# A change to a kernel

A Trainium2 kernel in Tile for eight cores. Each change is traced through the code before it is run; then its result is given, and at the end why.

## The inputs

From the reference program:

~~~python
kernel_name = 'mk_adaln_d1_jaxref_r4_85f897'
~~~

The reference program's inputs, by name, type and shape, before any split over the cores:

~~~text
L0_attn_x: bfloat16 [1, 2048, 1024]
L0_attn_Wq: bfloat16 [1024, 1024]
L0_attn_Wk: bfloat16 [1024, 256]
L0_attn_Wv: bfloat16 [1024, 256]
L0_attn_Wo: bfloat16 [1024, 1024]
L0_ffn_route_w: bfloat16 [8, 1024]
L0_ffn_A: bfloat16 [8, 16, 1024]
L0_ffn_Bw: bfloat16 [8, 1024, 16]
L0_c: bfloat16 [1, 1024]
L0_wmod: bfloat16 [1024, 6144]
~~~

## The kernel

This version passes the check below.

~~~python
from contextlib import ExitStack
import numpy as np
import concourse.bass as bass
from concourse import mybir
F32 = mybir.dt.float32
BF = mybir.dt.bfloat16
FP16 = mybir.dt.float16
U32 = mybir.dt.uint32
I32 = mybir.dt.int32
L_LO, L_HI, V_HI = 1e-32, 1e36, 100.0
ACT = mybir.ActivationFunctionType
ALU = mybir.AluOpType
AX = mybir.AxisListType
ET = mybir.EngineType
PSUM = bass.MemoryType.PSUM
GROUPS = [list(range(8))]
MESH = ("core_a", "core_b", "hbm")
SCALE = 1.0 / float(np.sqrt(32.0))
STAND = 3.4 / (0.7978845608 * 32.0)
NC = 8
CT = 256
TK = 32
def input_shard_spec():
    return {
        "L0_attn_Wq": (None, MESH),
        "L0_attn_Wk": (None, MESH),
        "L0_attn_Wv": (None, MESH),
    }
def _tables():
    import ml_dtypes
    bf = ml_dtypes.bfloat16
    inv = (1.0 / 500000.0 ** (np.arange(0, 32, 2, dtype=np.float32) / 32)).astype(np.float32)
    fr = np.outer(np.arange(2048, dtype=np.float32), inv).astype(np.float32)
    c, s = np.cos(fr), np.sin(fr)
    cc = np.concatenate([c, c], 1).reshape(16, 128, 32).transpose(1, 0, 2)
    ss = np.concatenate([s, s], 1).reshape(16, 128, 32).transpose(1, 0, 2)
    rope = np.stack([cc, ss], 2).reshape(128, 16 * 2 * 32).astype(np.float16)
    eye = np.eye(128, dtype=np.float32)
    i = np.arange(128)
    pm = 0.25 * np.concatenate([i[:, None] // 4 == i[None, :] // 4, i[:, None] % 32 == i[None, :] % 32], 1)
    pm = np.ascontiguousarray(pm).astype(np.float32)
    iota = np.tile(np.arange(8, dtype=np.float32), (128, 1))
    f32c = np.ascontiguousarray(np.concatenate([eye, iota], 1)).astype(np.float32)
    km = np.where(i[None, :] < i[:, None], -1e30, 0.0)
    bfc = np.concatenate([km, eye, km.T], 1).astype(bf)
    return dict(rope=rope, pm=pm, f32c=f32c, bfc=bfc, eyeh=eye.astype(np.float16))
def kernel(tc, ins, outs):
    nc = tc.nc
    tb = {k: nc.inline_tensor(v, name="k_" + k) for k, v in _tables().items()}
    with ExitStack() as st:
        _body(tc, nc, ins, outs[0], tb, st)
def _after(tc, inst, dep):
    tc.add_manual_dep(inst.ins, dep.ins.name, mybir.DependencyInfo(
        mybir.DependencyClass.Sync, mybir.DependencyReason.DATA), reason="order")
def _body(tc, nc, ins, out, tb, st):
    x = ins["L0_attn_x"]
    cst = st.enter_context(tc.sbuf_pool(name="cst", bufs=1))
    big = st.enter_context(tc.sbuf_pool(name="big", bufs=1))
    wk = st.enter_context(tc.sbuf_pool(name="wk", bufs=3))
    ppool = st.enter_context(tc.sbuf_pool(name="pp", bufs=6))
    ps_s = st.enter_context(tc.tile_pool(name="ps_s", bufs=2, space=PSUM))
    ps_v = st.enter_context(tc.tile_pool(name="ps_v", bufs=1, space=PSUM))
    ps_m = st.enter_context(tc.tile_pool(name="ps_m", bufs=3, space=PSUM))
    def mm(shape, dt, name):
        return ps_m.tile(shape, dt, tag="mm", name=name)
    hold = [0]
    def take():
        while hold[0] >= 2:
            yield -1
        hold[0] += 1
    def free():
        hold[0] -= 1
    startup = ExitStack()
    startup.enter_context(tc.manual_schedule(engines={ET.PE, ET.Activation, ET.DVE, ET.Pool, ET.SP}))
    nc.scalar.preload_act_table_set("natural_log_exp_and_others")
    pid = nc.sync.partition_id()
    cb_ = cst.tile([128, 8], BF, name="c_in")
    nc.scalar.dma_start(out=cb_[:], in_=ins["L0_c"][0, :].rearrange("(p k) -> p k", k=8))
    pmt = cst.tile([128, 2, 128], F32, name="pmt")
    nc.scalar.dma_start(out=pmt[:].rearrange("p a b -> p (a b)"), in_=tb["pm"][:, :])
    idh = cst.tile([128, 128], FP16, name="idh")
    nc.scalar.dma_start(out=idh[:], in_=tb["eyeh"][:, :])
    wm = big.tile([128, 6, 8, 128], BF, name="wm")
    wmv = ins["L0_wmod"].rearrange("(p k) (m c) -> p k m c", k=8, m=6)
    def load_wm(m):
        return nc.sync.dma_start(out=wm[:, m], in_=wmv[:, :, m, bass.ds(pid * 128, 128)])
    xo = big.tile([128, NC, 256], BF, name="xo")
    xv = x[0].rearrange("(c s) (h d) -> h s c d", c=NC, h=4)
    xa = big.tile([128, NC, 256], BF, name="xa")
    xav = x[0].rearrange("(c r t) (h f) -> r (t h) c f", c=NC, r=8, h=4)
    def load_xa(a, b):
        return nc.sync.dma_start(out=xa[:, a:b, :], in_=xav[bass.ds(pid, 1), :, a:b, :].rearrange("o p c f -> (o p) c f"))
    load_xa(0, 1)
    load_wm(1)
    load_wm(0)
    wqkv = big.tile([128, 8, 192], BF, name="wqkv")
    nc.sync.dma_start(out=wqkv[:, :, 0:128], in_=ins["L0_attn_Wq"].rearrange("(k p) n -> p k n", p=128))
    nc.sync.dma_start(out=wqkv[:, :, 128:160], in_=ins["L0_attn_Wk"].rearrange("(k p) n -> p k n", p=128))
    nc.sync.dma_start(out=wqkv[:, :, 160:192], in_=ins["L0_attn_Wv"].rearrange("(k p) n -> p k n", p=128))
    rope = cst.tile([128, 16, 2, 32], FP16, name="rope")
    nc.sync.dma_start(out=rope[:].rearrange("p t a d -> p (t a d)"), in_=tb["rope"][:, :])
    fc = cst.tile([128, 136], F32, name="fc")
    bfc = cst.tile([128, 384], BF, name="bfc")
    nc.sync.dma_start(out=bfc[:], in_=tb["bfc"][:, :])
    def late0(dep):
        _after(tc, load_xa(1, 4), dep)
        _after(tc, nc.sync.dma_start(out=fc[:], in_=tb["f32c"][:, :]), dep)
        _after(tc, load_xa(4, 8), dep)
    eyef, iota8 = fc[:, 0:128], fc[:, 128:136]
    kmask, idb, qmask = bfc[:, 0:128], bfc[:, 128:256], bfc[:, 256:384]
    wo = big.tile([128, 8, 1024], BF, name="wo")
    an = big.tile([128, 1024], BF, name="an")
    rn = big.tile([8, 1024], BF, name="rn")
    bwn = big.tile([128, 8, 8, 16], BF, name="bwn")
    def late1(dep):
        for m in (2, 4, 3, 5):
            _after(tc, load_wm(m), dep)
        _after(tc, nc.sync.dma_start(out=an[:], in_=ins["L0_ffn_A"].rearrange("e r d -> (e r) d")), dep)
        _after(tc, nc.sync.dma_start(out=rn[:], in_=ins["L0_ffn_route_w"][:, :]), dep)
    def late2(dep):
        for h in range(4):
            _after(tc, nc.sync.dma_start(out=xo[32 * h:32 * h + 32, :, :], in_=xv[h, bass.ds(pid * TK, TK), :, :]), dep)
        wov = ins["L0_attn_Wo"].rearrange("(k p) n -> p k n", p=128)
        bwv = ins["L0_ffn_Bw"].rearrange("e (j p) r -> p e j r", p=128)
        for k in range(8):
            _after(tc, nc.sync.dma_start(out=bwn[:, k], in_=bwv[:, k]), dep)
        for k in range(8):
            _after(tc, nc.sync.dma_start(out=wo[:, k], in_=wov[:, k]), dep)
    q4s = [big.tile([128, 2, 4, 64], FP16, name=f"q4_{c}") for c in range(NC)]
    k4s = [big.tile([128, 2, 2, 64], FP16, name=f"k4_{c}") for c in range(NC)]
    V = big.tile([128, 16, 33], BF, name="V")
    ones = cst.tile([128, 128], F32, name="ones")
    onesh = cst.tile([128, 128], FP16, name="onesh")
    half = cst.tile([128, 2], F32, name="half")
    Lst = cst.tile([128, NC, 8], F32, name="Lst")
    nc.gpsimd.memset(half[:, 0:1], -0.5)
    nc.gpsimd.memset(half[:, 1:2], 0.5)
    nc.gpsimd.memset(onesh[:], 0.0)
    nc.gpsimd.memset(onesh[0:1, :], 1.0)
    wb = cst.tile([128, 192], FP16, name="wb")
    nc.gpsimd.memset(wb[:], 0.0)
    ab = cst.tile([128, 144], FP16, name="ab")
    nc.gpsimd.memset(ab[:], 0.0)
    nc.gpsimd.memset(V[:, :, 32:33], 1.0)
    nc.gpsimd.memset(ones[:], 1.0)
    def init_qk(c):
        nc.gpsimd.memset(q4s[c][:, :, :, 32:64], 0.0)
        nc.gpsimd.memset(k4s[c][:, :, :, 32:33], 1.0)
        nc.gpsimd.memset(k4s[c][:, :, :, 33:64], 0.0)
    kT2 = big.tile([128, 2, 2048], FP16, name="kT2")
    nc.vector.memset(kT2[64:128, 0, :], 0.0)
    nc.vector.memset(kT2[0:64, 1, :], 0.0)
    for c in range(NC):
        init_qk(c)
    scs = cst.tile([128, 8, 3], BF, name="scs")
    def silu_c():
        cf = cst.tile([128, 8], F32, name="cf")
        nc.vector.tensor_copy(cf[:], cb_[:])
        ce = cst.tile([128, 8], F32, name="ce")
        nc.scalar.activation(ce[:], cf[:], ACT.Exp, scale=-1.0)
        yield
        nc.vector.tensor_scalar(ce[:], ce[:], 1.0, None, op0=ALU.add)
        nc.vector.reciprocal(ce[:], ce[:])
        nc.vector.tensor_tensor(cf[:], cf[:], ce[:], op=ALU.mult)
        res = cst.tile([128, 8], F32, name="res")
        nc.vector.tensor_copy(scs[:, :, 0], cf[:])
        nc.vector.tensor_tensor(res[:], cf[:], scs[:, :, 0], op=ALU.subtract)
        yield
        nc.vector.tensor_copy(scs[:, :, 1], res[:])
        nc.vector.tensor_tensor(res[:], res[:], scs[:, :, 1], op=ALU.subtract)
        nc.vector.tensor_copy(scs[:, :, 2], res[:])
        yield
    def mods(ms, tag, out_m):
        n = len(ms)
        pm = mm([128, n, 3], F32, "pm" + tag)
        for i, m in enumerate(ms):
            for k in range(8):
                nc.tensor.matmul(pm[:, i, :], lhsT=wm[:, m, k, :], rhs=scs[:, k, :],
                                 start=(k == 0), stop=(k == 7))
        if tag == "a":
            yield
        mod1 = cst.tile([128, n], F32, name="mod1" + tag)
        red = nc.vector.tensor_reduce(mod1[:], pm[:], axis=AX.X, op=ALU.add)
        if tag == "a":
            late0(red)
        mod = cst.tile([128, 8, n], F32, name="mod" + tag)
        with tc.collective(replica_groups=GROUPS, shared_outs=[mod[:]], sems=1, stream="m" + tag) as cc:
            (recv,) = cc.sems
            inc = cc.remote_dma_broadcast_einops(mod[:], mod1[:], remote_sem=recv, repeat="R p f -> S p R f")
            cc.wait_inc(recv, inc, acquire=[mod[:]])
        out_m.update({m: mod[:, :, i] for i, m in enumerate(ms)})
        yield 0
    def ln_stats(srcs, tag, w):
        n = len(srcs)
        st6 = wk.tile([128, n, 6], F32, tag="st6" + tag, name="st6" + tag)
        mv = wk.tile([128, 2, n], F32, tag="mv" + tag, name="mv" + tag)
        for i, src in enumerate(srcs):
            nc.vector.bn_stats(st6[:, i, :], src)
            nc.vector.bn_aggr(mv[:, :, i], st6[:, i, :])
        return mv
    def ln_mean(mv, tag, w):
        n = mv.shape[2]
        sq = wk.tile([128, n], F32, tag="sq" + tag, name="sq" + tag)
        nc.vector.tensor_tensor(sq[:], mv[:, 0, :], mv[:, 0, :], op=ALU.mult)
        nc.vector.tensor_tensor(mv[:, 1, :], mv[:, 1, :], sq[:], op=ALU.add)
        pl = mm([128, 2, n], F32, "pl")
        nc.tensor.matmul(pl[:].rearrange("p a n -> p (a n)"), lhsT=pmt[:, w, :], rhs=mv[:].rearrange("p a n -> p (a n)"),
                         start=True, stop=True)
        ms = wk.tile([128, 2, n], F32, tag="ms" + tag, name="ms" + tag)
        nc.vector.tensor_copy(ms[:], pl[:])
        d = wk.tile([128, n], F32, tag="d" + tag, name="d" + tag)
        nc.vector.tensor_tensor(d[:], ms[:, 0, :], ms[:, 0, :], op=ALU.mult)
        nc.vector.tensor_tensor(d[:], ms[:, 1, :], d[:], op=ALU.subtract)
        nc.vector.tensor_scalar(d[:], d[:], 0.0, 1e-5, op0=ALU.max, op1=ALU.add)
        return ms, d
    def ln_rstd(ms, d, tag, w):
        n = d.shape[1]
        rs = wk.tile([128, n], F32, tag="rs" + tag, name="rs" + tag)
        nc.gpsimd.tensor_tensor(rs[:], d[:], half[:, 0:1].to_broadcast([128, n]), op=ALU.pow)
        return rs
    def xhat(src, ms, rs, i, tag, eng=None):
        xh = wk.tile([128, 256], FP16, tag="xh" + tag, name="xh" + tag, bufs=8 if tag == "1" else 2)
        (eng or nc.vector).tensor_scalar(xh[:], src, ms[:, 0, i:i + 1], rs[:, i:i + 1], op0=ALU.subtract, op1=ALU.mult)
        return xh
    def xh_transposed(xh, dst, order, act=False):
        pt = mm([128, 2, 128], FP16, "pth")
        for k in range(2):
            nc.tensor.transpose(pt[:, k, :], xh[:, k * 128:(k + 1) * 128], idh[:])
        (nc.scalar.copy if act else nc.vector.tensor_copy)(dst.rearrange("p (h k) t -> p k h t", h=4),
                              pt[:].rearrange("p k (%s) -> p k h t" % order, h=4))
    gathered = set()
    hTg = [big.tile([128, 8, 8, TK], FP16, name=f"hTg{c}") for c in range(NC)]
    hown = [big.tile([128, 8, TK], FP16, name=f"hown{c}") for c in range(NC)]
    def send_h(c):
        g = hTg[c]
        with tc.collective(replica_groups=GROUPS, shared_outs=[g[:]], sems=1, stream=f"h{c % 2}") as cc:
            (recv,) = cc.sems
            inc = cc.remote_dma_broadcast_einops(g[:], hown[c][:], remote_sem=recv, repeat="R p k t -> S p k R t")
            cc.wait_inc(recv, inc, acquire=[g[:]])
        gathered.add(c)
    def ln1(cs, send=True):
        n = len(cs)
        t = "n%d" % n
        st6 = wk.tile([128, n, 6], F32, tag="st6" + t, name="st6" + t)
        mv = wk.tile([128, 2, n], F32, tag="mv" + t, name="mv" + t)
        for i, c in enumerate(cs):
            nc.vector.bn_stats(st6[:, i, :], xa[:, c, :])
            nc.vector.bn_aggr(mv[:, :, i], st6[:, i, :])
            yield 1
        ms, d = ln_mean(mv, t, 0)
        yield 2
        rs = ln_rstd(ms, d, t, 0)
        yield 2
        if cs[0] == 4:
            nb = wk.tile([128, n], F32, tag="nb", name="nb")
            nc.vector.scalar_tensor_tensor(nb[:], ms[:, 0, :], -1.0, rs[:], op0=ALU.mult, op1=ALU.mult)
            xhs = []
            for i, c in enumerate(cs):
                xh = wk.tile([128, 256], FP16, tag="xh1", name="xh1", bufs=8)
                nc.scalar.activation(xh[:], xa[:, c, :], ACT.Identity, scale=rs[:, i:i + 1], bias=nb[:, i:i + 1])
                xhs.append(xh)
                yield 1
        else:
            xhs = [xhat(xa[:, c, :], ms, rs, i, "1") for i, c in enumerate(cs)]
        yield 2
        for i, c in enumerate(cs):
            xh_transposed(xhs[i], hown[c][:], "t h", cs[0] == 4)
            if send:
                send_h(c)
            yield 1
    P = {}
    M2 = {}
    def prep_post():
        def gate(raw, name):
            sg = cst.tile([128, 8], F32, name=name + "_s")
            nc.vector.tensor_scalar(sg[:], raw, 0.0, 2.0, op0=ALU.is_ge, op1=ALU.mult)
            mg = cst.tile([128, 8], F32, name=name + "_m")
            nc.vector.tensor_scalar(mg[:], raw, -1.0, None, op0=ALU.mult)
            nc.vector.tensor_tensor(mg[:], mg[:], raw, op=ALU.max)
            nc.vector.tensor_scalar(mg[:], mg[:], 0.25, None, op0=ALU.max)
            nc.vector.tensor_scalar(sg[:], sg[:], -1.0, None, op0=ALU.add)
            nc.vector.tensor_tensor(mg[:], mg[:], sg[:], op=ALU.mult)
            return mg
        arr = big.tile([128, 8, 136], BF, name="arr")
        pa = mm([128, 8, 128], BF, "pa")
        for k in range(8):
            nc.tensor.transpose(pa[:, k, :], an[:, k * 128:(k + 1) * 128], idb)
        nc.scalar.copy(arr[:, :, 0:128], pa[:])
        yield 1
        pr = mm([128, 8, 8], BF, "pr")
        for k in range(8):
            nc.tensor.transpose(pr[:, k, :], rn[:, k * 128:(k + 1) * 128], idb[0:8, 0:8])
        nc.vector.tensor_copy(arr[:, :, 128:136], pr[:])
        yield 2
        ga = gate(M2[2], "ga")
        gab = big.tile([128, 256], F32, name="gab")
        yield from take()
        pg = mm([128, 256], F32, "pg")
        for h in range(4):
            dg = wk.tile([128, 2, 128], F32, tag="dg", name="dg")
            for k in range(2):
                nc.scalar.activation(dg[:, k, :], eyef, ACT.Copy, scale=ga[:, h * 2 + k:h * 2 + k + 1])
            yield 2
            nc.tensor.matmul(pg[32 * h:32 * h + 32, :], lhsT=ones[:, 0:32], rhs=dg[:].rearrange("p a b -> p (a b)"),
                             start=True, stop=True, tile_position=(0, 32 * h), skip_group_check=True)
        nc.vector.tensor_copy(gab[:], pg[:])
        free()
        yield 1
        cb1 = cst.tile([128, 8], F32, name="cb1")
        nc.vector.tensor_scalar(cb1[:], M2[4], 1.0, None, op0=ALU.add)
        sbh = cst.tile([128, 8], FP16, name="sbh")
        nc.vector.tensor_copy(sbh[:], M2[3])
        ar = big.tile([128, 8, 144], FP16, name="ar")
        rf = wk.tile([128, 8, 8], F32, tag="rf", name="rf")
        nc.vector.tensor_tensor(rf[:], arr[:, :, 128:136], cb1[:].unsqueeze(2).to_broadcast([128, 8, 8]), op=ALU.mult)
        nc.vector.tensor_copy(ar[:, :, 128:136], rf[:])
        nc.vector.tensor_tensor(ar[:, :, 136:144], rf[:], ar[:, :, 128:136], op=ALU.subtract)
        for k in range(8):
            if k % 2:
                nc.scalar.activation(ar[:, k, 0:128], arr[:, k, 0:128], ACT.Copy, scale=cb1[:, k:k + 1])
            else:
                nc.vector.tensor_scalar(ar[:, k, 0:128], arr[:, k, 0:128], cb1[:, k:k + 1], None, op0=ALU.mult)
            if k % 2 == 1:
                yield 1
        yield 1
        pb_ = mm([1, 136], F32, "pbias")
        for k in range(8):
            nc.tensor.matmul(pb_[:], lhsT=sbh[:, k:k + 1], rhs=arr[:, k, :], start=(k == 0), stop=(k == 7))
        abf = cst.tile([1, 136], F32, name="abf")
        nc.vector.tensor_copy(abf[:], pb_[:])
        nc.vector.tensor_copy(ab[0:1, 0:136], abf[:])
        nc.vector.tensor_tensor(ab[0:1, 136:144], abf[:, 128:136], ab[0:1, 128:136], op=ALU.subtract)
        yield 1
        gb = gate(M2[5], "gb")
        bwr = big.tile([128, 8, 8, 16], BF, name="bwr")
        for j in range(8):
            nc.vector.tensor_scalar(bwr[:, j], bwn[:, :, j, :], gb[:, j:j + 1], None, op0=ALU.mult)
            if j % 2 == 1:
                yield 1
        yield 2
        pb = mm([128, 8, 128], BF, "pb")
        for j in range(8):
            nc.tensor.transpose(pb[:, j, :], bwr[:, j].rearrange("p e r -> p (e r)"), idb)
        bwg = big.tile([128, 1024], BF, name="bwg")
        nc.vector.tensor_copy(bwg[:], pb[:].rearrange("p a b -> p (a b)"))
        iexp = cst.tile([TK, 128], F32, name="iexp")
        nc.vector.tensor_copy(iexp[:].rearrange("p (e r) -> p e r", r=16), iota8[0:TK].unsqueeze(2).to_broadcast([TK, 8, 16]))
        P.update(iexp=iexp, gab=gab, ar=ar, ab=ab, bwg=bwg)
        yield 1
    qT = big.tile([128, 2, 2048], FP16, name="qT")
    wf = big.tile([128, 8, 192], FP16, name="wf")
    kap = cst.tile([128, 1], F32, name="kap")
    def fold_wqkv(M):
        ca1 = cst.tile([128, 8], F32, name="ca1")
        nc.vector.tensor_scalar(ca1[:], M[1], 1.0, None, op0=ALU.add)
        sah = cst.tile([128, 8], FP16, name="sah")
        nc.vector.tensor_copy(sah[:], M[0])
        stand_scale()
        for k in (5, 7, 6, 4, 3, 2, 1, 0):
            if k % 3 == 2:
                nc.scalar.activation(wf[:, k, :], wqkv[:, k, :], ACT.Copy, scale=ca1[:, k:k + 1])
            else:
                nc.vector.tensor_scalar(wf[:, k, :], wqkv[:, k, :], ca1[:, k:k + 1], None, op0=ALU.mult)
        yield
        pb = mm([1, 192], F32, "pbq")
        for k in range(8):
            nc.tensor.matmul(pb[:], lhsT=sah[:, k:k + 1], rhs=wqkv[:, k, :], start=(k == 0), stop=(k == 7))
        nc.vector.tensor_copy(wb[0:1, :], pb[:])
    def stand_scale():
        sq = cst.tile([128, 8, 32], F32, name="sq")
        s1 = cst.tile([128, 1], F32, name="s1")
        nc.scalar.activation(sq[:], wqkv[:, :, 128:160], ACT.Square, accum_out=s1[:])
        pk = mm([128, 1], F32, "pkap")
        nc.tensor.matmul(pk[:], lhsT=ones[:], rhs=s1[:], start=True, stop=True)
        nc.vector.tensor_copy(kap[:], pk[:])
        nc.gpsimd.tensor_tensor(kap[:], kap[:], half[:, 1:2], op=ALU.pow)
        nc.gpsimd.tensor_scalar(kap[:], kap[:], -STAND, None, op0=ALU.mult)
    def exact_block0():
        q4, k4 = q4s[0], k4s[0]
        pt = mm([128, 3, 128], FP16, "pt0")
        for p in range(2):
            nc.tensor.transpose(pt[:, p, :], q4[:, 0, 2 * p:2 * p + 2, :].rearrange("p h d -> p (h d)"), idh[:])
        nc.tensor.transpose(pt[:, 2, :], k4[:, 0].rearrange("p j d -> p (j d)"), idh[:])
        qk0 = wk.tile([128, 3, 128], FP16, tag="qk0", name="qk0")
        nc.vector.tensor_copy(qk0[:], pt[:])
        yield 1
        mx = wk.tile([128, 2, 2], F32, tag="mx", name="mx")
        pdd = [mm([128, 2, 128], F32, "s00") for j in range(2)]
        for j in range(2):
            nc.tensor.matmul(pdd[j][:], lhsT=idb, rhs=qmask.unsqueeze(1).to_broadcast([128, 2, 128]),
                             start=True, stop=False, skip_group_check=True)
        for p in range(2):
            for j in range(2):
                nc.tensor.matmul(pdd[j][:, p, :], lhsT=qk0[64 * j:64 * j + 32, p, :],
                                 rhs=qk0[64 * j:64 * j + 32, 2, :], start=False, stop=True,
                                 tile_position=(64 * j, 0), skip_group_check=True)
        yield 1
        for j in range(2):
            nc.vector.tensor_reduce(mx[:, :, j], pdd[j][:], axis=AX.X, op=ALU.max)
        nc.vector.tensor_scalar(q4[:, 0, :, 32], mx[:].rearrange("p a j -> p (a j)"), -1.0, None, op0=ALU.mult)
    first_mm = {}
    def qkv(c):
        q4, k4 = q4s[c], k4s[c]
        yield from take()
        ps = mm([128, 2, 192], F32, "qkv")
        def rope_of(b0, n):
            bs = slice(b0, b0 + n)
            t0 = c * 2 + b0
            A = wk.tile([128, 2, 5, 32], FP16, tag="rA", name="rA")
            B = wk.tile([128, 2, 5, 32], FP16, tag="rB", name="rB")
            src = ps[:, bs, 0:160].rearrange("p b (h d) -> p b h d", d=32)
            nc.vector.tensor_tensor(A[:, bs], src, rope[:, t0:t0 + n, 0, :].unsqueeze(2).to_broadcast([128, n, 5, 32]), op=ALU.mult)
            nc.vector.tensor_tensor(B[:, bs], src, rope[:, t0:t0 + n, 1, :].unsqueeze(2).to_broadcast([128, n, 5, 32]), op=ALU.mult)
            nc.vector.tensor_tensor(q4[:, bs, :, 0:16], A[:, bs, 0:4, 0:16], B[:, bs, 0:4, 16:32], op=ALU.subtract)
            nc.vector.tensor_tensor(q4[:, bs, :, 16:32], A[:, bs, 0:4, 16:32], B[:, bs, 0:4, 0:16], op=ALU.add)
            def kb(t, lo):
                return t[:, bs, 4:5, lo:lo + 16].to_broadcast([128, n, 2, 16])
            nc.vector.tensor_tensor(k4[:, bs, :, 0:16], kb(A, 0), kb(B, 16), op=ALU.subtract)
            nc.vector.tensor_tensor(k4[:, bs, :, 16:32], kb(A, 16), kb(B, 0), op=ALU.add)
            (nc.scalar.copy if c < 4 else nc.vector.tensor_copy)(V[:, t0:t0 + n, 0:32], ps[:, bs, 160:192])
        def stand_of(b0, n):
            l1 = wk.tile([128, 2, 4], F32, tag="l1", name="l1")
            nc.vector.tensor_reduce(l1[:, b0:b0 + n], q4[:, b0:b0 + n, :, 0:32], axis=AX.X, op=ALU.add,
                                    apply_absolute_value=True)
            nc.vector.tensor_scalar(q4[:, b0:b0 + n, :, 32], l1[:, b0:b0 + n], kap[:, 0:1], None, op0=ALU.mult)
        for b in range(2):
            for k in range(8):
                i = nc.tensor.matmul(ps[:, b, :],
                                     lhsT=hTg[c][:, k, 4 * b:4 * b + 4, :].rearrange("p r t -> p (r t)"),
                                     rhs=wf[:, k, :], start=(k == 0), stop=False)
                if c not in first_mm:
                    first_mm[c] = i
                if k % 2 == 1 and k < 7:
                    yield 1
            nc.tensor.matmul(ps[:, b, :], lhsT=onesh[:], rhs=wb[:], start=False, stop=True)
            if c == 0:
                rope_of(b, 1)
                if b == 1:
                    stand_of(1, 1)
                    free()
                    yield 2
                    yield from exact_block0()
                    hold[0] += 1
            elif b == 1:
                rope_of(0, 2)
                stand_of(0, 2)
            if b == 1:
                free()
            yield 1
        yield 4
        pq = mm([128, 3, 256], FP16, "pq")
        for b in range(2):
            for p in range(2):
                nc.tensor.transpose(pq[:, p, b * 128:(b + 1) * 128],
                                    q4[:, b, 2 * p:2 * p + 2, :].rearrange("p h d -> p (h d)"), idh[:])
            nc.tensor.transpose(pq[:, 2, b * 128:(b + 1) * 128], k4[:, b].rearrange("p j d -> p (j d)"), idh[:])
        nc.vector.tensor_copy(kT2[0:64, 0, c * CT:(c + 1) * CT], pq[0:64, 2, :])
        nc.vector.tensor_copy(kT2[64:128, 1, c * CT:(c + 1) * CT], pq[64:128, 2, :])
        (nc.scalar.copy if c < 4 else nc.vector.tensor_copy)(qT[:, :, c * CT:(c + 1) * CT], pq[:, 0:2, :])
        yield 1
    ctx = {}
    cgs = {}
    def emit_S(stp):
        c, kb = stp["k"]
        off = max(0, kb - 2 * c) * 128
        s = ps_s.tile([128, 2, 2, CT], F32, tag="s", name="s")
        diag = kb >= 2 * c
        for j in range(2):
            if diag:
                nc.tensor.matmul(s[:, j, :, off:off + 128], lhsT=idb, rhs=kmask.unsqueeze(1).to_broadcast([128, 2, 128]),
                                 start=True, stop=False, skip_group_check=True)
            nc.tensor.matmul(s[:, j, :, off:], lhsT=kT2[:, j, kb * 128:(kb + 1) * 128],
                             rhs=qT[:, :, c * CT + off:(c + 1) * CT],
                             start=not diag, stop=True, skip_group_check=True)
        Pt = ppool.tile([128, 2, 2, CT], BF, tag="P", name="P")
        nc.scalar.activation(Pt[:, :, :, off:], s[:, :, :, off:], ACT.Exp, scale=SCALE)
        stp["P"] = Pt
    def emit_PV(stp):
        c, kb = stp["k"]
        if kb == 0:
            ctx[c] = ps_v.tile([128, 2, 2, 2, 33], F32, tag="pv", name="pv")
        pv = ctx[c]
        Pt = stp["P"]
        for j in range(2):
            for p in range(2):
                for b in range(max(0, kb - 2 * c), 2):
                    nc.tensor.matmul(pv[:, j, p, b, :], lhsT=Pt[:, j, p, b * 128:(b + 1) * 128], rhs=V[:, kb, :],
                                     start=(kb == 0 and j == 0 and b == 0 and p == 0), stop=(kb == 2 * c + b),
                                     skip_group_check=True)
        if kb < 2 * c + 1:
            return
        ctxn = wk.tile([128, 2, 2, 2, 32], BF, tag="ctxn", name="ctxn")
        L = Lst[:, c, :].rearrange("p (j q b) -> p j q b", j=2, q=2)
        nc.vector.tensor_copy(L, pv[:, :, :, :, 32])
        rc = wk.tile([128, 2, 2, 2], F32, tag="rc", name="rc")
        nc.vector.reciprocal(rc[:], L)
        for j in range(2):
            nc.vector.tensor_tensor(ctxn[:, :, :, j, :].rearrange("t b p d -> t p b d"), pv[:, j, :, :, 0:32],
                                    rc[:, j].unsqueeze(3).to_broadcast([128, 2, 2, 32]), op=ALU.mult)
        if c >= NC - 2:
            range_ok(c)
        ctx[c] = ctxn
    oks = {}
    def range_ok(c):
        lo, n = (0, NC - 1) if c == NC - 2 else (NC - 1, 1)
        v = Lst[:, lo:lo + n, :].rearrange("p c l -> p (c l)")
        cl = wk.tile([128, n * 8], F32, tag="cl%d" % n, name="cl", bufs=1)
        nc.vector.tensor_scalar(cl[:], v, L_LO, L_HI, op0=ALU.max, op1=ALU.min)
        nc.vector.tensor_tensor(cl[:], cl[:], v, op=ALU.is_equal)
        if c == NC - 2:
            va = wk.tile([128, 1], F32, tag="va", name="va", bufs=1)
            nc.vector.tensor_reduce(va[:], V[:, :, 0:32], axis=AX.XY, op=ALU.max, apply_absolute_value=True)
            nc.vector.tensor_scalar(va[:], va[:], V_HI, None, op0=ALU.is_le)
            nc.vector.tensor_scalar(cl[:], cl[:], va[:, 0:1], None, op0=ALU.mult)
        ok = wk.tile([128, 1], F32, tag="ok%d" % n, name="ok", bufs=1)
        nc.vector.tensor_reduce(ok[:], cl[:], axis=AX.X, op=ALU.min)
        oks[c] = ok
    def send_ctx(c):
        ctxn = ctx[c]
        pc = mm([128, CT], BF, "pc")
        for b in range(2):
            nc.tensor.transpose(pc[:, b * 128:(b + 1) * 128], ctxn[:, b].rearrange("p a b d -> p (a b d)"), idb)
        last = c == NC - 1
        w = TK + 2 if last else TK
        ctxT = wk.tile([128, 8, w], BF, tag="ctxT%d" % w, name="ctxT", bufs=1 if last else None)
        if last:
            nc.vector.tensor_tensor(ctxT[:, :, TK:w], oks[c][:].unsqueeze(2).to_broadcast([128, 8, 2]),
                                    oks[c - 1][:].unsqueeze(2).to_broadcast([128, 8, 2]), op=ALU.mult)
        nc.vector.tensor_copy(ctxT[:, :, 0:TK], pc[:].rearrange("p (s t) -> p s t", t=TK))
        cg = big.tile([128, 8, w], BF, name=f"cg{c}")
        with tc.collective(replica_groups=GROUPS, shared_outs=[cg[:]], sems=1, stream=f"a{c % 2}") as cc:
            (recv,) = cc.sems
            inc = cc.remote_dma_broadcast_einops(cg[:], ctxT[:], remote_sem=recv, rearrange="R p S t -> S p R t")
            cc.wait_inc(recv, inc, acquire=[cg[:]])
        cgs[c] = cg
    def post(c):
        cg = cgs[c]
        gab, ar, ab, bwg = P["gab"], P["ar"], P["ab"], P["bwg"]
        yield from take()
        w = mm([128, 256], F32, "w")
        for r in range(8):
            for n in range(4):
                nc.tensor.matmul(w[32 * n:32 * n + 32, :], lhsT=cg[:, r, 0:TK], rhs=wo[:, r, n * 256:(n + 1) * 256],
                                 start=(r == 0), stop=(r == 7), tile_position=(0, 32 * n), skip_group_check=True)
            if r == 3:
                yield 1
        x1 = wk.tile([128, 256], F32, tag="x1", name="x1")
        nc.vector.tensor_tensor(x1[:], w[:], gab[:], op=ALU.mult)
        free()
        (nc.vector if c >= NC - 2 else nc.gpsimd).tensor_tensor(x1[:], x1[:], xo[:, c, :], op=ALU.add)
        mv = ln_stats([x1[:]], "2", 1)
        yield 2
        ms, d = ln_mean(mv, "2", 1)
        yield 2
        rs = ln_rstd(ms, d, "2", 1)
        xh = xhat(x1[:], ms, rs, 0, "2")
        yield 2
        h2 = wk.tile([128, 8, TK], FP16, tag="h2", name="h2")
        xh_transposed(xh, h2[:], "h t")
        yield 2
        pr = mm([128, 48], F32, "pr2")
        for k in range(8):
            nc.tensor.matmul(pr[0:TK, 32:48], lhsT=h2[:, k, :], rhs=ar[:, k, 128:144], start=(k == 0), stop=False,
                             skip_group_check=True)
        nc.tensor.matmul(pr[0:TK, 32:48], lhsT=onesh[:, 0:TK], rhs=ab[:, 128:144], start=False, stop=True,
                         skip_group_check=True)
        lg = wk.tile([TK, 16], F32, tag="lg", name="lg")
        nc.vector.tensor_copy(lg[:, 8:16], pr[0:TK, 40:48])
        nc.vector.tensor_tensor(lg[:, 0:8], pr[0:TK, 32:40], lg[:, 8:16], op=ALU.add)
        ph = mm([128, TK], F32, "ph")
        for k in range(8):
            nc.tensor.matmul(ph[:], lhsT=ar[:, k, 0:128], rhs=h2[:, k, :], start=(k == 0), stop=False)
        nc.tensor.matmul(ph[:], lhsT=ab[:, 0:128], rhs=onesh[:, 0:1].to_broadcast([128, TK]), start=False, stop=True)
        m8 = wk.tile([TK, 8], F32, tag="m8", name="m8")
        nc.vector.max(m8[:], lg[:, 0:8])
        i8 = wk.tile([TK, 8], U32, tag="i8", name="i8")
        nc.vector.max_index(i8[:], m8[:], lg[:, 0:8])
        ix = wk.tile([TK, 1], F32, tag="ix", name="ix")
        nc.vector.tensor_copy(ix[:], i8[:, 0:1])
        rw = wk.tile([TK, 128], F32, tag="rw", name="rw")
        nc.vector.tensor_scalar(rw[:], P["iexp"][0:TK, :], ix[:, 0:1], m8[:, 0:1], op0=ALU.is_equal, op1=ALU.mult)
        hs = wk.tile([128, TK], F32, tag="hs", name="hs")
        nc.vector.tensor_copy(hs[:], ph[:])
        yield 2
        pw = mm([128, TK], F32, "pw")
        nc.tensor.transpose(pw[:], rw[:], eyef[0:TK, 0:TK])
        whT = wk.tile([128, TK], BF, tag="whT", name="whT")
        nc.vector.tensor_tensor(whT[:], pw[:], hs[:], op=ALU.mult)
        yield 2
        po = mm([128, 256], F32, "po")
        for n in range(4):
            nc.tensor.matmul(po[32 * n:32 * n + 32, :], lhsT=whT[:], rhs=bwg[:, n * 256:(n + 1) * 256],
                             start=True, stop=True, tile_position=(0, 32 * n), skip_group_check=True)
        x2 = wk.tile([128, 256], BF, tag="x2", name="x2")
        nc.vector.tensor_tensor(x2[:], po[:], x1[:], op=ALU.add)
        og = big.tile([128, 8, 256], BF, name=f"og{c % 4}", tag=f"og{c % 4}")
        with tc.collective(replica_groups=GROUPS, shared_outs=[og[:]], sems=1, stream=f"o{c % 2}") as cc:
            (recv,) = cc.sems
            inc = cc.remote_dma_broadcast_einops(og[:], x2[:], remote_sem=recv, repeat="R p f -> S p R f")
            cc.wait_inc(recv, inc, acquire=[og[:]])
        for h in range(4):
            eng = nc.scalar if (c == NC - 1 and h % 2) else nc.sync
            eng.dma_start(out=out[0, c * CT:(c + 1) * CT, h * 256:(h + 1) * 256].rearrange("(r t) d -> t r d", t=TK),
                          in_=og[32 * h:32 * h + 32])
        yield 1
    def run(*gens):
        for g in gens:
            for _ in g:
                pass
    l0 = ln1([0], send=False)
    l1 = ln1([1, 2, 3], send=False)
    sc = silu_c()
    M1 = {}
    mg = mods((0, 1), "a", M1)
    next(l0)
    next(sc)
    next(l0)
    next(sc)
    next(l0)
    next(sc)
    next(l0)
    next(mg)
    next(mg)
    run(l0)
    send_h(0)
    run(fold_wqkv(M1))
    junk = ps_v.tile([128, 512], F32, tag="pv", name="junk")
    for _ in range(4):
        nc.tensor.matmul(junk[:, 0:384], lhsT=idh[:], rhs=wqkv[:, 0:2, :].rearrange("p a b -> p (a b)"),
                         start=True, stop=True)
    next(l1)
    next(l1)
    next(l1)
    q0 = qkv(0)
    for n in range(40):
        if next(q0, None) is None:
            break
        if n in (3, 5, 7, 8, 9, 10):
            next(l1)
        if n in (8, 9, 10):
            send_h(n - 7)
    run(l1)
    startup.close()
    tc.no_sync_barrier()
    steps = [dict(k=(c, kb)) for c in range(NC) for kb in range(2 * c + 2)]
    tasks = [("l4", lambda: ln1([4, 5, 6, 7])), ("q1", lambda: qkv(1)), ("mb", lambda: mods((2, 4, 3, 5), "b", M2)),
             ("q2", lambda: qkv(2)), ("q3", lambda: qkv(3)), ("q4", lambda: qkv(4)), ("pp", prep_post),
             ("q5", lambda: qkv(5)), ("p0", lambda: post(0)),
             ("p1", lambda: post(1)), ("q6", lambda: qkv(6)), ("p2", lambda: post(2)), ("p3", lambda: post(3)),
             ("q7", lambda: qkv(7)), ("p4", lambda: post(4)), ("p5", lambda: post(5)), ("p6", lambda: post(6))]
    sent = {}
    done = {"q0"}
    active = []
    LA = 2
    pe = [0.0]
    mm0 = nc.tensor.matmul
    def startable(name, i):
        if name[0] == "q":
            return int(name[1:]) in gathered
        if name[0] == "p" and name != "pp":
            return "pp" in done and sent.get(int(name[1:]), 10 ** 6) + 4 <= i
        return True
    def cost():
        return 0
    def advance(a, i):
        try:
            d = next(a[1])
            a[2] = i + abs(d)
            return d
        except StopIteration:
            active.remove(a)
            done.add(a[0])
    def fill(i, budget):
        n = 0
        while n < budget:
            k = 0
            while k < len(tasks) and len(active) < 3:
                if startable(tasks[k][0], i):
                    nm, f = tasks.pop(k)
                    active.append([nm, f(), i])
                else:
                    k += 1
                    if k > 2:
                        break
            a = next((a for a in active if a[2] <= i), None)
            if a is None:
                return
            if advance(a, i) != -1:
                n += 1
    def force(name):
        if name[0] == "q" and int(name[1:]) not in gathered:
            force("l1" if int(name[1:]) < 4 else "l4")
        while name not in done:
            a = next((a for a in active if a[0] == name), None)
            if a is None:
                k = next(k for k, t in enumerate(tasks) if t[0] == name)
                nm, f = tasks.pop(k)
                a = [nm, f(), 0]
                active.append(a)
            blocked = advance(a, 0) == -1
            for o in list(active):
                if o is not a and (blocked or o[0] == "l4"):
                    advance(o, 0)
    late1(first_mm[0])
    fill(0, 1)
    emitted = 0
    for i, s in enumerate(steps):
        c = s["k"][0]
        while emitted < min(len(steps), i + 1 + LA):
            force("q%d" % steps[emitted]["k"][0])
            if steps[emitted]["k"] == (2, 0):
                late2(first_mm[2])
            emit_S(steps[emitted])
            emitted += 1
        look = 3 if c < 2 else 7
        force("q%d" % steps[min(i + look, len(steps) - 1)]["k"][0])
        fill(i, 2)
        emit_PV(s)
        if i + 1 == len(steps) or steps[i + 1]["k"][0] != c:
            send_ctx(c)
            sent[c] = i
    active.insert(0, ["p7", post(NC - 1), 0])
    okr = cst.tile([128, 1], F32, name="okr")
    nc.vector.tensor_reduce(okr[:], cgs[NC - 1][:, :, TK], axis=AX.X, op=ALU.min)
    pf = mm([1, 1], F32, "pf")
    nc.tensor.matmul(pf[:], lhsT=okr[:], rhs=ones[:, 0:1], start=True, stop=True)
    bad = cst.tile([1, 1], I32, name="bad")
    nc.vector.tensor_scalar(bad[:], pf[:], 127.5, None, op0=ALU.is_lt)
    i = len(steps) + 4
    while active or tasks:
        fill(i, 1)
        for a in list(active):
            if advance(a, i) == -1:
                continue
        i += 1
    def exact_max(c):
        q4 = q4s[c]
        mx = wk.tile([128, 2, 2, 2], F32, tag="mxs", name="mxs", bufs=1)
        for b in range(2):
            nk = (2 * c + b + 1) * 128
            qs = slice(c * CT + b * 128, c * CT + (b + 1) * 128)
            for p in range(2):
                for j in range(2):
                    pieces = []
                    for k0 in range(0, nk, 1024):
                        kn = min(1024, nk - k0)
                        s = ps_s.tile([128, 1024], F32, tag="s", name="sx")
                        for k1 in range(k0, k0 + kn, 512):
                            n1 = min(512, k0 + kn - k1)
                            diag = k1 + n1 == nk
                            o = s[:, k1 - k0:k1 - k0 + n1]
                            nc.tensor.matmul(o, lhsT=qT[64 * j:64 * j + 32, p, qs],
                                             rhs=kT2[64 * j:64 * j + 32, j, k1:k1 + n1], start=True, stop=not diag,
                                             tile_position=(64 * j, 0), skip_group_check=True)
                            if diag:
                                nc.tensor.matmul(o[:, n1 - 128:n1], lhsT=idb, rhs=qmask, start=False, stop=True,
                                                 skip_group_check=True)
                        m = wk.tile([128, 1], F32, tag="mxp%d" % (k0 // 1024), name="mxp")
                        nc.vector.tensor_reduce(m[:], s[:, 0:kn], axis=AX.X, op=ALU.max)
                        pieces.append(m)
                    if len(pieces) > 1:
                        nc.vector.tensor_tensor(pieces[0][:], pieces[0][:], pieces[1][:], op=ALU.max)
                    nc.vector.tensor_scalar(mx[:, b, p, j:j + 1], pieces[0][:], -1.0, None, op0=ALU.mult)
        nc.vector.tensor_copy(q4[:, :, :, 32], mx[:].rearrange("t b p j -> t b (p j)"))
        pq = mm([128, 2, 256], FP16, "pqx")
        for b in range(2):
            for p in range(2):
                nc.tensor.transpose(pq[:, p, b * 128:(b + 1) * 128],
                                    q4[:, b, 2 * p:2 * p + 2, :].rearrange("p h d -> p (h d)"), idh[:])
        nc.vector.tensor_copy(qT[:, :, c * CT:(c + 1) * CT], pq[:])
    redo = nc.values_load(bad[0:1, 0:1], min_val=0, max_val=1)
    with tc.If(redo > 0):
        for c in range(NC):
            exact_max(c)
            for kb in range(2 * c + 2):
                stp = dict(k=(c, kb))
                emit_S(stp)
                emit_PV(stp)
            send_ctx(c)
            run(post(c))
~~~

## The check

Each version is built for the chip and then run in the instruction-level simulator with its race detector on. The run must end, and the outputs must be finite and agree with the reference within bounds. A version can fail by a data race, a semaphore race, a deadlock, NaN or inf, wrong values, a read of memory that it has not written, or a refusal by the build. The simulator fills memory that was never written with NaN and refuses most reads of bytes that still belong to an earlier tile. Tile gives a tile its slot at its first write; tiles of one tag take their slots in the order in which the code first writes them, while other ready work may be reordered; a deadlock over slots is found when the kernel is built. The race detector takes semaphore waits and drains, with what follows from them, as order. Queue order serves between TensorE's matmuls and transposes, except in the row-tile case below; on another engine it does not order a compute instruction's write after an earlier compute instruction's read, whatever the distance. It also counts as data races, when nothing orders them, two engines on one PSUM bank and 32-partition quadrant, reads included; two matmuls from different row tiles of one tiling mode into one bank and quadrant; and two Pool instructions in which different Q7 cores both read or both write the same 16 partitions, the cores being counted from each operand's start partition. A wait on an engine's compute instruction covers its earlier compute instructions. Most reads of SBUF or PSUM bytes last written under another tensor's name are refused, padding included.

## Change 1, to the kernel above

~~~diff
--- before.py
+++ after.py
@@ -549,15 +549,15 @@
         free()
         (nc.vector if c >= NC - 2 else nc.gpsimd).tensor_tensor(x1[:], x1[:], xo[:, c, :], op=ALU.add)
         mv = ln_stats([x1[:]], "2", 1)
-        yield 2
+        yield 1
         ms, d = ln_mean(mv, "2", 1)
-        yield 2
+        yield 1
         rs = ln_rstd(ms, d, "2", 1)
         xh = xhat(x1[:], ms, rs, 0, "2")
-        yield 2
+        yield 1
         h2 = wk.tile([128, 8, TK], FP16, tag="h2", name="h2")
         xh_transposed(xh, h2[:], "h t")
-        yield 2
+        yield 1
         pr = mm([128, 48], F32, "pr2")
         for k in range(8):
             nc.tensor.matmul(pr[0:TK, 32:48], lhsT=h2[:, k, :], rhs=ar[:, k, 128:144], start=(k == 0), stop=False,
@@ -581,12 +581,12 @@
         nc.vector.tensor_scalar(rw[:], P["iexp"][0:TK, :], ix[:, 0:1], m8[:, 0:1], op0=ALU.is_equal, op1=ALU.mult)
         hs = wk.tile([128, TK], F32, tag="hs", name="hs")
         nc.vector.tensor_copy(hs[:], ph[:])
-        yield 2
+        yield 1
         pw = mm([128, TK], F32, "pw")
         nc.tensor.transpose(pw[:], rw[:], eyef[0:TK, 0:TK])
         whT = wk.tile([128, TK], BF, tag="whT", name="whT")
         nc.vector.tensor_tensor(whT[:], pw[:], hs[:], op=ALU.mult)
-        yield 2
+        yield 1
         po = mm([128, 256], F32, "po")
         for n in range(4):
             nc.tensor.matmul(po[32 * n:32 * n + 32, :], lhsT=whT[:], rhs=bwg[:, n * 256:(n + 1) * 256],
@@ -658,7 +658,7 @@
         if name[0] == "q":
             return int(name[1:]) in gathered
         if name[0] == "p" and name != "pp":
-            return "pp" in done and sent.get(int(name[1:]), 10 ** 6) + 4 <= i
+            return "pp" in done and sent.get(int(name[1:]), 10 ** 6) + 3 <= i
         return True
     def cost():
         return 0
@@ -674,7 +674,7 @@
         n = 0
         while n < budget:
             k = 0
-            while k < len(tasks) and len(active) < 3:
+            while k < len(tasks) and len(active) < 4:
                 if startable(tasks[k][0], i):
                     nm, f = tasks.pop(k)
                     active.append([nm, f(), i])
~~~

### Trace

1. The diff by hunk.
 - Hunk 1, `post`: the four yields after `ln_stats`, `ln_mean`, `xhat` and `xh_transposed` go from 2 to 1. Touched across those yields: wk tags x1, mv2, ms2, d2, rs2, xh2, h2.
 - Hunk 2, `post`: the yields after `hs` and `whT` go from 2 to 1. Touched: rw, hs, whT and the mm tiles pw and po.
 - Hunk 3, `startable`: a post may start at `sent + 3` rather than `sent + 4`. Touched: when `cg` is read.
 - Hunk 4, `fill`: `len(active) < 3` becomes 4. Touched: how many generators interleave over tag mm (3 PSUM slots) and the wk tags.
 No instruction, operand, shape, semaphore or byte count changes. Only the order in which the code emits work changes.

2. What does a yield value do? `advance` sets `a[2] = i + abs(d)`. `fill` takes the first active with `a[2] <= i` and spends at most 2 units per step. With yield 1, a post is eligible once per step. The two oldest eligible generators therefore take both units, and younger ones move only when an older one sleeps or is blocked (-1, which costs no unit).

3. Can four actives overfill PSUM tag mm? Tiles held across a yield are `qkv` (take/free), `w` in `post` (take, one yield, free) and `pg` in `prep_post` (take/free). `take` loops `while hold[0] >= 2`, so two slots are held at most, whatever the active count. Every other mm tile reached after startup (pmb, pl, pth, pq, pr2, ph, pw, po, pa, pr, pbias, pb, pc, pf, pqx) is written and evacuated with no yield between. In `post`, pr2 is read into lg by code that precedes the first matmul into ph, so ph can use the slot that pr2 leaves. One slot always rotates. `exact_block0` and `mods` "a", which hold tiles without `take`, run only in startup. The fourth active adds a waiter, not a holder.

4. Can `take` livelock? In `fill`, a blocked one gets `a[2] = i + 1`, so it is passed over for that step. In `force`, `blocked` makes every other active advance once. The holders are among those, and each holder's remaining code reaches `free()` without another `take`. It ends.

5. x1 has 3 buffers (`wk` bufs=3) and lives from the w evacuation to x2. Four posts past x1 at once would be serious: the fourth x1 would wait for the first post's x2, while the fourth's pl, first written earlier in tag mm, would stand before the first's po. Does the new limit of 4 allow it? Attention columns finish at steps 1, 5, 11, 19, 29, 41, 55, 71, so posts may start no earlier than 4, 8, 14, 22, 32, 44, 58, and only after pp is done.

6. pp takes 21 units, with delays of 2 at several places, and shares with q3, q4, q5 and q6. Once pp is done, p0 and p1 enter, q5 being before them in the list and q6 after. q5 is forced by step 23 and q6 by 35 (`look` 7). Once p0 and p1 head the list they take one unit each per step, nine units each, and as a rough guess are gone near step 31. p2 and p3, later in the list, advance mainly after that. p4 and p5 end in the fifties. p6 starts at 58 and ends near 67. So about two posts run past x1 together, a third in a blocked step. A `force` round with `blocked` advances each other generator once; the fourth post would need two advances to write x1 and a third for pl, while the first stays unfinished. The FIFO preference closes this.

7. The tail: `active.insert(0, ["p7", ...])` bypasses the limit, and `for a in list(active)` advances everything. By step 71 p6 is through by the count above, and faster yields make that earlier than before. p7 is nearly or wholly alone.

8. xh2 has 2 buffers and is held over one yield. Previously yield 2 left a gap step in which a third post could write its xh. With yield 1, the oldest post is eligible on the next step and transposes first, so the pressure drops. Even a third xh would only wait for transposes that need nothing from it.

9. Early emission: could the fourth active make pp read before its source is written in code? `bwn` is loaded in `late2`, called when step (2, 0), index 6, is emitted, at i = 4. pp reads bwn on its 14th advance. Up to i = 3 `fill` spends 9 units, several on l4 and mb, and pp's own yields of 2 cost more steps. It cannot arrive. `M2` is filled on mb's first advance; mb stands before pp in the list with `a[2] = 0` and runs at i = 0. `an` and `rn` come from `late1`, called before the first `fill`.

10. Early q3 or q4: `startable` demands `gathered`; chunks 1 to 3 are sent in startup, and 4 to 7 only by l4, whose `send_h` precedes the membership. `kT2`, `qT` and V slices are per chunk, and rope temporaries live within one advance.

11. Does `sent + 3` break the cg read? `cgs[c]` is set in `send_ctx`, before `sent[c] = i`, and `cc.wait_inc(..., acquire=[cg[:]])` orders arrival with the w matmuls. The offset is only latency. An earlier start may stall PE, but the sending side's work precedes it in code on every core, so no core waits on itself.

12. Output collectives: streams `o0`/`o1` serve even and odd posts, `og{c % 4}` is reused by p4 after p0. Posts keep list order and identical order on all cores. p0 ends about 15 steps before p4 reaches og0, and the acquire and Tile's dependency on the four output DMAs order the reuse. Values do not depend on interleaving.

13. Weighing: no certain fault appears. The riskiest new access is a fourth post's x1 against three buffers; the first-eligible rule in `fill` with budget 2, together with the start spacing, closes it. A slot cycle in some blocked step remains the only, small doubt. The forecast is a pass.

Verdict before the run: it passes the check (chance of passing: 80 in 100).

### Result

The version passed the check.

## Why change 1 passed

A near version deadlocked:

~~~text
concourse.bass_interp.DeadlockException: Deadlock detected!
Tile x1_1694 (needed by I-1695, InstTensorTensor from kernel.py::548) is waiting for a slot of tag 'x1' (without tag= or offset=, a tile's tag is its name) of pool 'wk' (bufs=3); all of that tag's slots are held by x1_1530, x1_1553, x1_1671.
Tile xh2_1799 (needed by I-1800, InstTensorScalarPtr from kernel.py::223) is waiting for a slot of tag 'xh2' (without tag= or offset=, a tile's tag is its name) of pool 'wk' (bufs=2); all of that tag's slots are held by xh2_1718, xh2_1722.
If the tiles on a line above must be live at the same time, raise bufs= for their tag or give some of them another tag.
[cut]
~~~

From that version to this one:

~~~diff
--- before.py
+++ after.py
@@ -550,13 +550,13 @@
         (nc.vector if c >= NC - 2 else nc.gpsimd).tensor_tensor(x1[:], x1[:], xo[:, c, :], op=ALU.add)
         mv = ln_stats([x1[:]], "2", 1)
-        yield 2
+        yield 1
         ms, d = ln_mean(mv, "2", 1)
-        yield 2
+        yield 1
         rs = ln_rstd(ms, d, "2", 1)
         xh = xhat(x1[:], ms, rs, 0, "2")
-        yield 2
+        yield 1
         h2 = wk.tile([128, 8, TK], FP16, tag="h2", name="h2")
         xh_transposed(xh, h2[:], "h t")
-        yield 2
+        yield 1
         pr = mm([128, 48], F32, "pr2")
         for k in range(8):
@@ -582,10 +582,10 @@
         hs = wk.tile([128, TK], F32, tag="hs", name="hs")
         nc.vector.tensor_copy(hs[:], ph[:])
-        yield 2
+        yield 1
         pw = mm([128, TK], F32, "pw")
         nc.tensor.transpose(pw[:], rw[:], eyef[0:TK, 0:TK])
         whT = wk.tile([128, TK], BF, tag="whT", name="whT")
         nc.vector.tensor_tensor(whT[:], pw[:], hs[:], op=ALU.mult)
-        yield 2
+        yield 1
         po = mm([128, 256], F32, "po")
         for n in range(4):
~~~

The easiest place to break is tag x1: `wk` gives it 3 slots, and `x1` lives from the write from `w` until `x2` is formed. The change lets four generators be active (`len(active) < 4`) and starts posts one step earlier.

The near version has both of these and differs only in the six `yield 2` lines of `post`. Its build deadlocked: `x1_1694` waits while `x1_1530`, `x1_1553` and `x1_1671` hold all slots, and `xh2_1799` waits behind `xh2_1718` and `xh2_1722`. So three posts held x1 without having run the write of `x2`, its last reader, and a fourth stood at its first write of x1.

The code gives the reason. `advance` sets `a[2] = i + abs(d)`, `fill` takes the first active with `a[2] <= i`, and the main loop calls `fill(i, 2)`. With 2, a post sleeps every other step, so two units per step can carry four posts nearly in lockstep. With 1, two posts ahead of the others are ready every step, take both units of `fill` and finish, and younger posts mostly wait before x1.

Why the fourth x1 blocks the first is likely tag order: its `pl` is first written in code before older posts' later mm tiles, and a tag's tiles are first written in code order. The message, which is cut, names no mm tile in the part printed.

On a chip. No chip run of this version is shown, and a pass in the simulator leaves that open.

The trace in hindsight. The forecast was right. Steps 5 and 6 decided it: they named the fourth x1 against three buffers and the first-eligible rule, which is what the near run shows.

Step 1 lists rs2 among the tags touched across the yields of `post`, but `rs` is written and last read inside one advance. Step 6, "pp takes 21 units": `prep_post` runs 19 yields besides those of `take`, so 20 units. Step 2, "move only when an older one sleeps or is blocked": `force` also advances its named generator, an active `l4` beside it and, when the named one is blocked, every other. Step 8 is not refuted by the near run: `xh2_1799` stands among its waiters, but the transposes it waits for need nothing from it; they need an mm slot, likely queued behind the fourth post's `pl`.

Steps 6, 7 and 12 rested on estimated finish steps ("near step 31", "near 67"), and step 9 left out advances by `force`. The pass settles those doubts for the build and simulator.

To carry over. When a change alters how many generators interleave or how long each sleeps, count how many can sit at once between a tile's first write and its last read, and compare that with the tag's `bufs`, using the picker's order and budget.
